# Macaron block: expert feed-forward, attention, then a second expert feed-forward

A Trainium2 kernel in raw Bass, and a series of changes to it. Each change is traced through the code, then its result is given.

The kernel runs a gated eight-expert feed-forward, multi-head attention and a second gated feed-forward, with PE doing every matrix product into PSUM banks such as `psX`, `psS`, `psP` and `psO`, each used as a pair. ACT applies Relu and Exp and drains banks, DVE does statistics, row maxima, splits and reductions, Pool computes low-order parts, and DMA queues move weights and reshaped rows. The attention walks the batches through `bodies`, each batch as quads of `STEPS` = 16 steps, and `side_steps` interleaves projections for later quads and the maxima of the next quad with the scores of the current one. Every engine has its own program, and all order between engines comes from named semaphores with counted thresholds.

## The inputs

The reference program's inputs, by name, type and shape:

~~~text
L0_attn_x: float32 [8, 512, 128]
L0_attn_Wq: float32 [128, 1024]
L0_attn_bq: float32 [1024]
L0_attn_Wk: float32 [128, 64]
L0_attn_bk: float32 [64]
L0_attn_Wv: float32 [128, 64]
L0_attn_bv: float32 [64]
L0_attn_Wo: float32 [1024, 128]
L0_attn_bo: float32 [128]
L0_ffn_gate_w: float32 [128, 8]
L0_ffn_gate_b: float32 [8]
L0_ffn_w1: float32 [8, 128, 128]
L0_ffn_b1: float32 [8, 128]
L0_ffn_w2: float32 [8, 128, 128]
L0_ffn_b2: float32 [8, 128]
L0_ffn_w3: float32 [8, 128, 128]
L0_ffn_b3: float32 [8, 128]
~~~

## The kernel

This version passes the check below. Parts that the changes do not touch are left out, as marked.

~~~python
from contextlib import ExitStack
import concourse.bass as bass
from concourse import mybir
F32 = mybir.dt.float32
F32R = mybir.dt.float32r
ALU = mybir.AluOpType
ACT = mybir.ActivationFunctionType
AX = mybir.AxisListType
P = 128
EPS = 1e-5
def wait(engine, semaphore, value):
    if isinstance(value, int) and value <= 0:
        return
    engine.wait_ge(semaphore, value)
def at(start, count=1):
    return slice(start, start + count) if isinstance(start, int) else bass.ds(start, count)
def macaron_kernel(nc, x, Wq, bq, Wk, bk, Wv, bv, Wo, bo, gate_w, gate_b, w1, b1, w2, b2, w3, b3, out):
    B, S, D = x.shape
    E = gate_w.shape[1]
    DK = Wk.shape[1]
    H = Wq.shape[1] // DK
    TPB = S // P
    NT = B * TPB
    NCH = H * DK // P
    SLOT = 32
    GROUPS = B // TPB
    QUADS = H // TPB
    HPQ = H // QUADS
    STEPS = HPQ * TPB
    SCALE = float(DK) ** -0.5
    assert D == P and E == 8 and DK == 64 and TPB == 4 and HPQ == 4
    with ExitStack() as ctx:
        def sb(name, shape, dt=F32):
            return ctx.enter_context(nc.sbuf_tensor(name, shape, dt))
        def bank(name):
            return ctx.enter_context(nc.psum_tensor(name, [P, 512], F32))
        def sem(name):
            return ctx.enter_context(nc.semaphore(name))
# ... lines 39 to 73 left out
        VB = t2[:, 1, :].rearrange("p (j d) -> p j d", j=TPB)
# ... lines 75 to 80 left out
        wd = nc.dram_tensor("wd", [E, B, TPB, P], F32, kind="Internal").ap()
# ... lines 82 to 84 left out
        def small(k):
            return wb1[:, 5 + k // 2, 256 * (k % 2):256 * (k % 2 + 1)].rearrange("p (t e) -> p t e", e=E)
        pt, ta, tb, oh1, oh2, wtok = (small(k) for k in range(6))
        brow = wb1[0:ROWS, 4, 0:P]
        QA = sb("QA", [P, QUADS, HPQ, S], F32R)
        QB = sb("QB", [P, QUADS, HPQ, S], F32R)
        XA = sb("XA", [P, 2, S], F32R)
        KA = sb("KA", [P, S], F32R)
        KB = sb("KB", [P, S], F32R)
# ... lines 94 to 100 left out
        rzd = nc.dram_tensor("rzd", [2, 2, 2, S], F32, kind="Internal").ap()
        OT = sb("OT_xnT", [P, NCH, S])
        PT = picksT[:, :, :, :].rearrange("p u b t -> p (u b t)").rearrange("p (n s) -> p n s", s=S)
        PD = 4
# ... lines 105 to 111 left out
        OZ = wb1
        xh = QB[:, 0:2, :, :].rearrange("p u h s -> p (u h) s")
        xl = QB[:, 2:4, :, :].rearrange("p u h s -> p (u h) s")
        def xnT(f, b):
            return PT[:, b % PD, :] if f else OT[:, b, :]
# ... lines 117 to 149 left out
        F = [ffn_sems(0), ffn_sems(1)]
# ... lines 151 to 172 left out
        def x0_use(b, idx):
            return X0_START + X0_PER_B * b + idx
        def x1_use(b, idx):
            return X1_PER_B * b + idx
# ... lines 177 to 186 left out
        def x0_of_k(b):
            return 0 if isinstance(b, int) and b == 0 else x0_use(b - 1, 4)
        def x0_of_v(b):
            return 3 if isinstance(b, int) and b == 0 else x0_use(b - 1, 5)
        def x1_of_xt(b):
            return 0 if isinstance(b, int) and b == 0 else x1_use(b - 1, 3)
# ... lines 193 to 197 left out
        def x1_of_op(b):
            return x1_use(b, 5) if isinstance(b, int) and b == B - 1 else x1_use(b + 1, 1)
        def x1_of_yt(b):
            return x1_use(b, 6) if isinstance(b, int) and b == B - 1 else x1_use(b + 1, 2)
        X1_ALL = X1_PER_B * B
        LAG = 3
        def side_steps(i, n, has_prev, has_next):
            todo = []
            if i or has_prev:
                if n == 6:
                    todo.append(("reciprocals", None))
            if i < 2 or has_next:
                qb, qi = (0, i + 2) if i < 2 else (1, i - 2)
                for ch, steps in ((0, (3, 4, 5, 6, 7)), (1, (7, 8, 9, 10, 15) if i == 1 else (8, 9, 10, 11, 15))):
                    if n == steps[0]:
                        todo.append(("q", (qb, qi, ch)))
                    if n == steps[1]:
                        todo.append(("q_high", (qb, qi, ch)))
                    if n in steps[2:4]:
                        todo.append(("q_low", (qb, qi, ch, steps.index(n) - 2)))
                    if n == steps[4]:
                        todo.append(("q_copy", (qb, qi, ch)))
            if i == 1 and has_next:
                todo += {7: [("x_normal", None)], 9: [("x_turn", None)], 10: [("x_turned", None)], 11: [("x_low", None)],
                         12: [("k", None)], 13: [("k_high", None)], 14: [("k_low", None)]}.get(n, [])
            if i == 2 and has_next:
                todo += {0: [("v", None)], 1: [("v_bias", None)]}.get(n, [])
            if i < QUADS - 1 or has_next:
                for k in range(STEPS):
                    if k * 13 // STEPS == n:
                        todo.append(("max", k))
                if n == 13:
                    todo.append(("max_row", None))
            if (i or has_prev) and n in (13, 14):
                todo.append(("scale", n - 13))
            if has_prev and i == 1:
                todo += {0: [("out", 0)], 1: [("out", 1)], 2: [("out", 2)], 3: [("out", 3)],
                         4: [("y_bias", None)], 6: [("y_back", None)], 7: [("add_y", None)]}.get(n, [])
            return todo
        def before(b, i, n, steps):
            if n >= steps:
                return b, i, n - steps
            return (b, i - 1, n - steps + STEPS) if i else (b - 1, QUADS - 1, n - steps + STEPS)
# ... lines 241 to 256 left out
        PARTS = [slice(0, NT // 2), slice(NT // 2, NT), slice(0, TPB), slice(TPB, NT), slice(0, NT - TPB), slice(NT - TPB, NT)]
        def bodies(engine, body):
            body(0, False, True)
            with engine.Fori(1, B - 1) as b:
                body(b, True, True)
            body(B - 1, True, False)
        @block.sync
        def _(sp):
# ... lines 265 to 286 left out
            def weights_out(f):
                s = F[f]
                for g in range(GROUPS):
                    sp.wait_ge(s["wT_ready"], g + 1)
                    for j in range(TPB):
                        sp.dma_start(wd[:, TPB * g:TPB * (g + 1), j, :], wT[SLOT * j:SLOT * j + E, TPB * g:TPB * (g + 1), :]
# ... lines 293 to 323 left out
            def attention():
                sp.wait_ge(s_wl, 4)
                sp.dma_start(wos[:, :, :], Wo.rearrange("(c p) n -> p c n", p=P)).then_inc(s_wo, 16)
                place_max_row(0, 0)
                def body(b, has_prev, has_next):
                    for i in range(QUADS):
                        if i:
                            send_sums(b, i - 1)
                        elif has_prev:
                            send_sums(b - 1, QUADS - 1)
                        if i + 1 < QUADS:
                            place_max_row(b, i + 1)
                        elif has_next:
                            place_max_row(b + 1, 0)
# ... lines 338 to 347 left out
        def _(pool):
            pool.memset(ident[:, :], 0.0).then_inc(s_id0, 1)
            pool.wait_ge(s_id0, 1)
            pool.affine_select(out=ident[:, :], in_=ident[:, :], compare_op=ALU.not_equal, fill=1.0, base=0,
# ... lines 352 to 357 left out
            def exp_low(b, i, n):
                N = STEPS * (QUADS * b + i) + n
# ... lines 360 to 385 left out
            def pads():
                pool.memset(indp[:, :, :], 0.0)
                pool.memset(wp, 0.0).then_inc(s_pads, 1)
            def experts(f):
                s = F[f]
                def split2(e, m):
                    pool.wait_ge(s["h2_high"], m + 1)
                    pool.tensor_tensor(h2l[:, e % 2, :], t2[:, e % 2, :], h2h[:, e % 2, :].bitcast(F32), ALU.subtract
                                       ).then_inc(s["h2_ready"], 1)
                def body(b):
                    for e in range(E):
                        split2(e, E * b + e)
                with pool.Fori(0, B) as b:
                    body(b)
                pool.wait_ge(s["h2_ready"], B * E)
                pool.memset(VB, 0.0).then_inc(s["VB_zeroed"], 1)
            def add_update(b):
                pool.wait_ge(s_uc, b)
                xb = xs[:, TPB * b:TPB * (b + 1), :].rearrange("p j d -> p (j d)")
                pool.tensor_tensor(xb, xb, wb1[:, b - 1, :], ALU.add).then_inc(s_u, 1)
            def attention():
# ... lines 407 to 411 left out
                for i in range(2):
                    for ch in range(2):
                        q_copy(0, i, ch)
                def body(b, has_prev, has_next):
                    for i in range(QUADS):
                        for n in range(STEPS):
                            if n % TPB != TPB - 1:
                                exp_low(b, i, n)
                            for stage, arg in side_steps(i, n, has_prev, has_next):
                                if stage == "q_copy":
                                    q_copy(b + arg[0], *arg[1:])
                                elif stage == "x_low":
                                    xa_low(b + 1)
# ... lines 425 to 434 left out
        def _(pe):
            pe.wait_ge(s_id, 1)
            pe.wait_ge(s_rows, 16 * 7)
            pe.transpose(psP[0][:, 0:ROWS], brow[:, :], ident[0:ROWS, 0:ROWS]).then_inc(s_bt, 1)
            def product(out, layer, e, high, low):
                pe.matmul(out, whi[:, layer, e, :], high, start=True, stop=False)
                pe.matmul(out, whi[:, layer, e, :], low, start=False, stop=False)
                return pe.matmul(out, wlo[:, layer, e, :], high, start=False, stop=True)
            def layer1(s, e, m, b):
                wait(pe, s["relu1_done"], m - 1)
                product(psS[e % 2][:, :], 0, e, xh[:, at(b), :].rearrange("p o s -> p (o s)"),
                        xl[:, at(b), :].rearrange("p o s -> p (o s)")).then_inc(s["l1_done"], 1)
            def layer2(s, e, m):
                pe.wait_ge(s["h1_ready"], m + 1)
                wait(pe, s["relu2_done"], m - 1)
                product(psP[e % 2][:, :], 1, e, h1h[:, e % 2, :], h1l[:, e % 2, :]).then_inc(s["l2_done"], 1)
            def layer3(s, e, m):
                pe.wait_ge(s["h2_ready"], m + 1)
                pe.wait_ge(s["l3_bank_free"], m + 1)
                product(psO[e % 2][:, :], 2, e, h2h[:, e % 2, :], h2l[:, e % 2, :]).then_inc(s["l3_done"], 1)
            def gate(f):
                s = F[f]
                def turn_x(b):
                    pe.wait_ge(s["xn_done"], TPB * (b + 1))
                    wait(pe, s["xnT_ready"], b - 1)
                    for j in range(TPB):
                        mm = pe.transpose(psS[b % 2][:, P * j:P * (j + 1)], xn[:, b % 2, j, :], ident[:, :])
                    mm.then_inc(s["xn_transposed"], 1)
                def logits(b):
                    if f == 0 and b == 0:
# ... lines 465 to 470 left out
                for stage, arg in gate_steps(f):
                    if stage == "turn":
# ... lines 473 to 477 left out
                        pending = arg
                    elif pending is not None and stage in ("bias", "weights", "stats", "reciprocals"):
                        logits(pending)
                        pending = None
                    if stage == "probs":
# ... lines 483 to 485 left out
                        for j in range(TPB):
                            mm = pe.transpose(psX[arg][:, P * j:P * (j + 1)], prs[:, arg, P * j:P * (j + 1)], ident[:, :])
                        mm.then_inc(s["probs_transposed"], 1)
                    elif stage == "picks":
                        pe.wait_ge(s["picked"], arg + 1)
                        if arg == 1:
                            pe.wait_ge(s["relu2_done"], 2)
                        elif f == 0:
                            pe.wait_ge(s_bc, 1)
                        for src, bank in ((indp, psX[arg]), (wp, psP[arg])):
                            for q in range(TPB):
                                b = TPB * arg + q
                                mm = pe.transpose(bank[:, P * q:P * (q + 1)],
                                                  src[:, TPB * b:TPB * (b + 1), :].rearrange("p t e -> p (t e)"), ident[:, :])
                            mm.then_inc(s["picks_transposed"], 1)
                    elif stage == "layer1":
                        if arg == 0:
                            pe.wait_ge(s["x_low"], 1)
                            if f == 0:
                                pe.wait_ge(s_wl, 1)
                        if arg < 2:
                            pe.wait_ge(s["xnT_ready"], B - 1 + arg)
                        layer1(s, arg, arg, 0)
                    elif stage == "layer2":
                        if f == 0:
                            pe.wait_ge(s_wl, 2)
                        if arg == 0:
                            pe.wait_ge(s["wT_ready"], 1)
                        layer2(s, arg, arg)
                    elif stage == "end_weigh":
                        for n in range(STEPS - LAG, STEPS):
                            weigh(B - 1, QUADS - 1, n)
                    elif stage == "out":
                        for k in arg:
                            out_proj(B - 1, k)
                    elif stage == "y_back":
                        y_back(B - 1)
                pe.wait_ge(s["indT_ready"], 1)
                pe.matmul(psX[0][:, 0:NT * E], ones[:, :], wtok[:, :, :].rearrange("p t e -> p (t e)"), start=True, stop=True
                          ).then_inc(s["picks_transposed"], 1)
            def experts(f):
                s = F[f]
                if f == 0:
                    pe.wait_ge(s_wl, 3)
                pe.wait_ge(s["x_low"], B)
                pe.wait_ge(s["wT_ready"], GROUPS)
                def body(b, has_next):
                    for e in range(E):
                        m = E * b + e
                        if e + 4 < E or has_next:
                            layer1(s, (e + 4) % E, m + 4, b if e + 4 < E else b + 1)
                        if e + 2 < E or has_next:
                            layer2(s, (e + 2) % E, m + 2)
                        layer3(s, e, m)
                body(0, True)
                with pe.Fori(1, B - 1) as b:
                    body(b, True)
                body(B - 1, False)
            def update(f):
                s = F[f]
                pe.wait_ge(s["v_ready"], 1)
                pe.wait_ge(s["wsum_done"], 1)
                pe.transpose(psX[0][:, 0:P], vrep[:, :, :].rearrange("p j e -> p (j e)"), ident[:, :]).then_inc(s["v_transposed"], 1)
                pe.wait_ge(s["VB_ready"], 1)
                for b in range(B - 3 if f == 0 else B):
                    apply_update(f, b)
# ... lines 552 to 561 left out
            def x_turn(b):
                pe.wait_ge(s_axn, b + 1)
                wait(pe, s_x1d, x1_of_xt(b))
                for j in range(TPB):
                    mm = pe.transpose(X1[:, P * j:P * (j + 1)], xn[:, 0, j, :], ident[:, :])
                mm.then_inc(s_x1f, 1)
            def k_proj(b):
                wait(pe, s_x1d, x1_of_xt(b) + 1)
                wait(pe, s_x0d, x0_of_k(b))
                pe.matmul(X0[:, :], wks[:, :], xaT, start=True, stop=True).then_inc(s_x0f, 1)
            def v_proj(b):
                bank = x0_bank(x0_of_v(b))
                if bank is X0:
                    wait(pe, s_x0d, x0_of_v(b))
                for j in range(TPB):
                    mm = pe.matmul(bank[:, DK * j:DK * (j + 1)], xaT[:, P * j:P * (j + 1)], wvs[:, :], start=True, stop=True)
                mm.then_inc(s_x0f, 1)
            def q_proj(b, i, ch):
                c = 2 * i + ch
                bank = x0_bank(x0_of_q(b, i, ch))
                if bank is X0:
                    wait(pe, s_x0d, x0_of_q(b, i, ch))
                if ch == 0:
                    pe.wait_ge(s_xal, b + 1)
                cols = slice(P * c, P * (c + 1))
                pe.matmul(bank[:, :], wqhi[:, cols], XA[:, 0, :], start=True, stop=False)
                pe.matmul(bank[:, :], wqhi[:, cols], XA[:, 1, :], start=False, stop=False)
                pe.matmul(bank[:, :], wqlo[:, cols], XA[:, 0, :], start=False, stop=True).then_inc(s_x0f, 1)
            def scores_for_max(b, i, k):
                g = QUADS * b + i
                if k in (0, STEPS // 2):
                    wait(pe, s_x0d, x0_of_q(b, i, 2 * k // STEPS) + 1)
                if k == 0:
                    if i == 0:
                        pe.wait_ge(s_khi, b + 1)
                wait(pe, s_max, STEPS * g + k - 1)
                h, j = k // TPB, k % TPB
                pe.matmul(psS[k % 2][:, :], QA[:, i, h, P * j:P * (j + 1)], (KAn if i == 0 else KA)[:, :], start=True, stop=True
                          ).then_inc(s_s, 1)
            def turn_max(b, i):
                pe.wait_ge(s_max, STEPS * (QUADS * b + i + 1))
                wait(pe, s_x1d, x1_of_mt(b, i))
                pe.transpose(X1[0:STEPS, 0:P], mx[:, i % 2, :], ident[:, :]).then_inc(s_x1f, 1)
            def scores(b, i, n):
                g = QUADS * b + i
                N = STEPS * g + n
                h, t = n // TPB, n % TPB
                if n == 0:
                    pe.wait_ge(s_mrow, 16 * (g + 1))
                    pe.wait_ge(s_qdup, 2 * (g + 1))
                    if i == 0:
                        pe.wait_ge(s_ksw, b + 1)
                wait(pe, s_exp, N - 1)
                ps = psP[n % 2][:, :]
                pe.matmul(ps, KA[:, P * t:P * (t + 1)], QA[:, i, h, :], start=True, stop=False)
                pe.matmul(ps, KB[:, P * t:P * (t + 1)], QB[:, i, h, :], start=False, stop=True).then_inc(s_st, 1)
            def weigh(b, i, n):
                N = STEPS * (QUADS * b + i) + n
                h, t = n // TPB, n % TPB
                if t == 0:
                    wait(pe, s_oz, HPQ * (QUADS * b + i) + h - 1)
                if n == 0 and i == 0:
                    pe.wait_ge(s_vsw, b + 1)
                    if isinstance(b, int) and b == 0:
                        pe.wait_ge(s_x0d, X0_START)
                if t == TPB - 1:
                    wait(pe, s_lod, HPQ * (QUADS * b + i) + h + 1)
                else:
                    wait(pe, s_lop, (TPB - 1) * (HPQ * (QUADS * b + i) + h) + t + 1)
                vh, vl = (v[:, t, h % 2:h % 2 + 2, :].rearrange("p u d -> p (u d)") for v in (Vh, Vl))
                ps = psO[h % 2][:, :]
                pe.matmul(ps, vh, Ph[:, n % PD, :], start=(t == 0), stop=False)
                pe.matmul(ps, vl, Ph[:, n % PD, :], start=False, stop=False)
                pe.matmul(ps, vh, Pl[:, n % PD, :], start=False, stop=(t == TPB - 1)).then_inc(s_pv, 1)
            def out_proj(b, k):
                if k == 0:
                    wait(pe, s_x1d, x1_of_op(b))
                    pe.wait_ge(s_wo, 16)
                pe.wait_ge(s_sc, QUADS * b + k + 1)
                for c in (2 * k, 2 * k + 1):
                    mm = pe.matmul(X1[:, :], wos[:, c, :], OT[:, c, :], start=(c == 0), stop=(c == NCH - 1))
                if c == NCH - 1:
                    mm.then_inc(s_x1f, 1)
            def y_back(b):
                wait(pe, s_x1d, x1_of_yt(b))
                for j in range(TPB):
                    mm = pe.transpose(X1[:, P * j:P * (j + 1)], yT[:, P * j:P * (j + 1)], ident[:, :])
                mm.then_inc(s_x1f, 1)
            def attention():
                pe.wait_ge(s_wa, 16 * 4)
# ... lines 652 to 660 left out
                for k in range(STEPS):
                    scores_for_max(0, 0, k)
                    if k == 1:
                        q_proj(0, 1, 0)
                    elif k == 3:
                        v_proj(0)
                    elif k == 5:
                        q_proj(0, 1, 1)
                turn_max(0, 0)
                def body(b, has_prev, has_next):
                    for i in range(QUADS):
                        for n in range(STEPS):
                            late = before(b, i, n, LAG) if n >= LAG or i or has_prev else None
                            if late and n == 0:
                                weigh(*late)
                            scores(b, i, n)
                            if n and ("max_row", None) in side_steps(i, n - 1, has_prev, has_next):
                                turn_max(*((b, i + 1) if i + 1 < QUADS else (b + 1, 0)))
                            for stage, arg in side_steps(i, n, has_prev, has_next):
                                nb, ni = (b, i + 1) if i + 1 < QUADS else (b + 1, 0)
                                if stage == "out":
                                    out_proj(b - 1, arg)
                                elif stage == "y_back":
                                    y_back(b - 1)
                                elif stage == "q":
                                    q_proj(b + arg[0], arg[1], arg[2])
                                elif stage == "x_turn":
                                    x_turn(b + 1)
                                elif stage == "k":
                                    k_proj(b + 1)
                                elif stage == "v":
                                    v_proj(b + 1)
                                elif stage == "max":
                                    scores_for_max(nb, ni, arg)
                            if late and n:
                                weigh(*late)
                bodies(pe, body)
            gate(0)
            experts(0)
            update(0)
            attention()
            gate(1)
            experts(1)
            update(1)
        @block.scalar
        def _(act):
            def relu1(s, e, m):
                act.wait_ge(s["l1_done"], m + 1)
                wait(act, s["h1_ready"], m - 1)
                act.activation(t1[:, e % 2, :], psS[e % 2][:, :], ACT.Relu, bias=bcol[:, R_B1 + e:R_B1 + e + 1]
                               ).then_inc(s["relu1_done"], 1)
            def relu2(s, e, m):
                act.wait_ge(s["l2_done"], m + 1)
                wait(act, s["h2_ready"], m - 1)
                act.activation(t2[:, e % 2, :], psP[e % 2][:, :], ACT.Relu, bias=bcol[:, R_B2 + e:R_B2 + e + 1]
                               ).then_inc(s["relu2_done"], 1)
                wait(act, s["l3_done"], m - 1)
                act.wait_ge(s["relu2_done"], m + 1)
                act.copy(h2h[:, e % 2, :], t2[:, e % 2, :]).then_inc(s["h2_high"], 1)
            def wq_high():
                act.copy(wqhi[:, :], wraw[3]).then_inc(s_wh, 1)
# ... lines 722 to 724 left out
            def gate(f):
                s = F[f]
                for stage, arg in gate_steps(f):
                    if stage == "turn":
# ... lines 729 to 732 left out
                        act.copy(xh[:, arg, :], psS[arg % 2][:, :])
                        act.copy(xnT(f, arg), psS[arg % 2][:, :]).then_inc(s["xnT_ready"], 1)
                    elif stage == "picks":
                        if f == 0:
                            act.wait_ge(s_wl, 2)
                        else:
                            act.wait_ge(s["x_low"], B - 1 + arg)
                        act.wait_ge(s["picks_transposed"], 2 * arg + 2)
                        act.copy(wT[:, TPB * arg:TPB * (arg + 1), :].rearrange("p b t -> p (b t)"), psP[arg][:, :]
                                 ).then_inc(s["wT_ready"], 1)
                    elif stage == "layer1":
                        if arg == 0:
# ... lines 745 to 750 left out
                    elif stage == "root":
                        root(arg)
                        if f == 0 and arg == 0:
                            act.wait_ge(s_bt, 1)
                            act.copy(bcol[:, :], psP[0][:, 0:ROWS]).then_inc(s_bc, 1)
                    elif stage == "exp":
                        act.wait_ge(s["logits_biased"], arg + 1)
# ... lines 758 to 763 left out
            def experts(f):
                s = F[f]
                def body(b, has_next):
                    for e in range(E):
                        m = E * b + e
                        if e + 4 < E or has_next:
                            relu1(s, (e + 4) % E, m + 4)
                        if e + 2 < E or has_next:
                            relu2(s, (e + 2) % E, m + 2)
                body(0, True)
                with act.Fori(1, B - 1) as b:
                    body(b, True)
                body(B - 1, False)
# ... lines 777 to 782 left out
            def k_high(b):
                wait(act, s_x0f, x0_of_k(b) + 1)
                wait(act, s_ksw, b)
                if not (isinstance(b, int) and b == 0):
                    act.wait_ge(s_s, STEPS * (QUADS * (b - 1) + 1))
# ... lines 788 to 797 left out
            def exponent(b, i, n):
                N = STEPS * (QUADS * b + i) + n
                act.wait_ge(s_st, N + 1)
                wait(act, s_pv, N - PD + 1)
                act.activation(PT[:, n % PD, :], psP[n % 2][:, :], ACT.Exp, scale=SCALE)
                act.activation(Ph[:, n % PD, :], psP[n % 2][:, :], ACT.Exp, scale=SCALE).then_inc(s_exp, 1)
            def take_head(b, i, h):
                act.wait_ge(s_pv, TPB * (H * b + HPQ * i + h + 1))
# ... lines 806 to 813 left out
            def attention():
# ... lines 815 to 826 left out
                root(3)
                def body(b, has_prev, has_next):
                    for i in range(QUADS):
                        for n in range(STEPS):
                            exponent(b, i, n)
                            for stage, arg in side_steps(i, n, has_prev, has_next):
                                if stage == "q_high":
                                    q_high(b + arg[0], *arg[1:])
                                elif stage == "x_turned":
                                    x_turned(b + 1)
                                elif stage == "k_high":
                                    k_high(b + 1)
                                elif stage == "y_bias":
                                    y_bias(b - 1)
                            if n % TPB == LAG and (n > LAG or i or has_prev):
                                hb, hi, hn = before(b, i, n, LAG + 1)
                                take_head(hb, hi, hn // TPB)
# ... lines 844 to 851 left out
        def _(dve):
# ... lines 853 to 870 left out
            def tile_stats(b):
                for j in range(TPB):
                    ins = dve.bn_stats(stats[:, at(TPB * b + j), :].rearrange("p o k -> p (o k)"),
                                       xs[:, at(TPB * b + j), :].rearrange("p o d -> p (o d)"))
                return ins
            def moments(k):
                t = PARTS[k]
                ln_link(dve.tensor_tensor(mean[:, t], stats[:, t, 1], stats[:, t, 4], ALU.add))
                ln_link(dve.tensor_tensor(mdif[:, t], stats[:, t, 1], stats[:, t, 4], ALU.subtract))
                ln_link(dve.tensor_tensor(var[:, t], stats[:, t, 2], stats[:, t, 5], ALU.add))
                ln_link(dve.tensor_tensor(sq[:, t], mdif[:, t], mdif[:, t], ALU.mult))
                ln_link(dve.tensor_scalar(var[:, t], var[:, t], 1.0 / D, EPS, ALU.mult, ALU.add))
                ln_link(dve.tensor_scalar(mean[:, t], mean[:, t], 0.5, None, ALU.mult))
                dve.scalar_tensor_tensor(out=var[:, t], in0=sq[:, t], scalar=0.25, in1=var[:, t], op0=ALU.mult, op1=ALU.add
                                         ).then_inc(s_var, 1)
            def split1(s, e, m):
                dve.wait_ge(s["relu1_done"], m + 1)
                wait(dve, s["l2_done"], m - 1)
                dve.tensor_copy(h1h[:, e % 2, :], t1[:, e % 2, :]).then_inc(s["h1_high"], 1)
# ... lines 890 to 892 left out
            def invert(k):
                dve.wait_ge(s_std, k + 1)
                ln_link(dve.reciprocal(rstd[:, PARTS[k]], std[:, PARTS[k]]))
            def gate(f):
# ... lines 897 to 919 left out
                def choose(g):
# ... lines 921 to 942 left out
                    link(dve.tensor_tensor(wtok[:, t, :], indp[:, t, 0:E], pt[:, t, :], ALU.mult))
                    dve.tensor_copy(wp[:, t, 0:E], wtok[:, t, :]).then_inc(s["picked"], 1)
                for stage, arg in gate_steps(f):
                    if stage == "stats":
# ... lines 947 to 985 left out
                for g in range(GROUPS):
                    dve.wait_ge(s["picks_transposed"], 2 * g + 1)
                    dve.tensor_copy(indT[:, TPB * g:TPB * (g + 1), :].rearrange("p b t -> p (b t)"), psX[g][:, :]
                                    ).then_inc(s["indT_ready"], 1)
                dve.wait_ge(s["picks_transposed"], 2 * GROUPS + 1)
                dve.tensor_reduce(wsum[:, :], psX[0][:, 0:NT * E].rearrange("p (t e) -> p e t", e=E), AX.X, ALU.add
                                  ).then_inc(s["wsum_done"], 1)
            def experts(f):
                s = F[f]
                if f == 0:
                    dve.wait_ge(s_bc, 1)
                dve.tensor_scalar(nb3[:, :], bcol[:, R_B3:R_B3 + E], -1.0, None, ALU.mult).then_inc(s["l3_bank_free"], 2)
                dve.wait_ge(s["l3_bank_free"], 2)
                for m in range(2, 4):
                    split1(s, m, m)
                def body(b, slot, last):
                    for e in range(E):
                        if e + 4 < E or not last:
                            split1(s, (e + 4) % E, E * b + e + 4)
                        if isinstance(b, int) and b == 0:
                            if e % 2 == 0:
                                dve.wait_ge(s_wbf[e // 2], 16 * (f + 1))
                        elif e == 0:
                            dve.wait_ge(s["wb_loaded"], 16 * b)
                        dve.wait_ge(s["l3_done"], E * b + e + 1)
                        z = psO[e % 2][:, :]
                        dve.scalar_tensor_tensor(out=z, in0=z, scalar=nb3[:, e:e + 1], in1=wbs[slot][:, e, :], op0=ALU.max,
                                                 op1=ALU.mult, accum_out=vacc[:, e, at(b)]
                                                 ).then_inc(s["l3_bank_free"], 1)
                body(0, 0, False)
                body(1, 1, False)
                with dve.Fori(1, B // 2 - 1) as c:
                    for slot in range(2):
                        body(2 * c + slot, slot, False)
                body(B - 2, 0, False)
                body(B - 1, 1, True)
            def update(f):
                s = F[f]
                count = [0]
                def link(ins):
                    count[0] += 1
                    ins.then_inc(s["v_chain"], 1)
                    dve.wait_ge(s["v_chain"], count[0])
                dve.wait_ge(s["l3_bank_free"], 2 + B * E)
                dve.wait_ge(s["wsum_done"], 1)
                link(dve.tensor_reduce(vv[:, 0, :], vacc[:, :, :], AX.X, ALU.add))
                link(dve.tensor_tensor(vv[:, 1, :], bcol[:, R_B3:R_B3 + E], wsum[:, :], ALU.mult))
                link(dve.tensor_tensor(vv[:, 0, :], vv[:, 0, :], vv[:, 1, :], ALU.add))
                dve.tensor_scalar(vrep[:, :, 0:E], vv[:, 0:1, :].to_broadcast([P, TPB, E]), 0.5, None, ALU.mult
                                  ).then_inc(s["v_ready"], 1)
                dve.wait_ge(s["v_transposed"], 1)
                dve.wait_ge(s["VB_zeroed"], 1)
                for j in range(TPB):
                    ins = dve.tensor_copy(VB[SLOT * j:SLOT * (j + 1), j, :], psX[0][SLOT * j:SLOT * (j + 1), 0:P])
                ins.then_inc(s["VB_ready"], 1)
                for b in range(1 if f == 0 else B):
                    dve.wait_ge(s["update_done"], b + 1)
                    xb = xs[:, TPB * b:TPB * (b + 1), :].rearrange("p j d -> p (j d)")
                    dve.tensor_tensor(xb, xb, update_banks[b % len(update_banks)][:, :], ALU.add).then_inc(s["x_updated"], 1)
            def x_normal(b):
                wait(dve, s_x1f, 0 if isinstance(b, int) and b == 0 else x1_of_xt(b - 1) + 1)
                for j in range(TPB):
                    t = at(TPB * b + j)
                    ins = dve.tensor_scalar(xn[:, 0, j, :], xs[:, t, :].rearrange("p o d -> p (o d)"), mean[:, t], rstd[:, t],
                                            ALU.subtract, ALU.mult)
                ins.then_inc(s_axn, 1)
            def k_low(b):
                dve.wait_ge(s_khi, b + 1)
                dve.scalar_tensor_tensor(out=KBn, in0=X0[0:DK, :], scalar=bcol[0:DK, R_BK:R_BK + 1], in1=KAn[0:DK, :],
                                         op0=ALU.add, op1=ALU.subtract).then_inc(s_x0d, 1)
            def v_bias(b):
                wait(dve, s_x0f, x0_of_v(b) + 1)
                wait(dve, s_vsw, b)
                dve.tensor_tensor(Vn, x0_bank(x0_of_v(b))[:, 0:TPB * DK].rearrange("p (j d) -> p j d", j=TPB),
                                  bvb[:, :].unsqueeze(1).to_broadcast([P, TPB, DK]), ALU.add).then_inc(s_x0d, 1)
            def q_low(b, i, ch, r):
                c = 2 * i + ch
                wait(dve, s_qhi, 2 * (QUADS * b + i) + ch + 1)
                rows = slice(DK * r, DK * (r + 1))
                ins = dve.scalar_tensor_tensor(out=QA[DK:2 * DK, i, 2 * ch + r, :], in0=x0_bank(x0_of_q(b, i, ch))[rows, :],
                                               scalar=bcol[rows, R_BQ + c:R_BQ + c + 1], in1=QA[0:DK, i, 2 * ch + r, :],
                                               op0=ALU.add, op1=ALU.subtract)
                if r == 1:
                    ins.then_inc(s_x0d, 1)
            def row_max(b, i, k):
                dve.wait_ge(s_s, STEPS * (QUADS * b + i) + k + 1)
                dve.tensor_reduce(mx[:, i % 2, k:k + 1], psS[k % 2][:, :], AX.X, ALU.max).then_inc(s_max, 1)
            def max_turned(b, i):
                wait(dve, s_x1f, x1_of_mt(b, i) + 1)
                wait(dve, s_mrow, 16 * (QUADS * b + i))
                dve.tensor_copy(mT, X1[0:STEPS, 0:P]).then_inc(s_x1d, 1)
            def switch_keys(b):
                wait(dve, s_st, H * TPB * b)
                wait(dve, s_x0d, x0_of_k(b) + 1)
                dve.tensor_copy(KA[:, :], KAn[:, :])
                dve.tensor_copy(KB[0:DK, :], KBn).then_inc(s_ksw, 1)
            def switch_values(b):
                wait(dve, s_pv, H * TPB * b)
                wait(dve, s_x0d, x0_of_v(b) + 1)
                for u in (0, 2):
                    ins = dve.tensor_copy(Vh[:, :, u, :], Vn)
# ... lines 1087 to 1101 left out
            def scale(b, i, par):
                g = QUADS * b + i
                slot = HPQ * (i % 2)
                if par == 0:
                    wait(dve, s_rzb, 32 * (g + 1))
                    if i == 0 and not (isinstance(b, int) and b == 0):
                        dve.wait_ge(s_x1f, x1_of_op(b - 1) + 1)
                rows = slice(DK * par, DK * (par + 1))
# ... lines 1110 to 1112 left out
                    ins.then_inc(s_sc, 1)
            def add_y(b):
                wait(dve, s_x1f, x1_of_yt(b) + 1)
                xb = xs[:, at(TPB * b, TPB), :]
                dve.tensor_tensor(xb, xb, X1[:, :].rearrange("p (j d) -> p j d", j=TPB), ALU.add).then_inc(s_x1d, 1)
            def attention():
                dve.wait_ge(F[0]["x_updated"], 1)
                tile_stats(0).then_inc(s_stats, 1)
                dve.wait_ge(s_stats, 3)
                moments(2)
                invert(2)
                x_normal(0)
                def updated_stats(b):
                    dve.wait_ge(s_u, b)
                    return tile_stats(b)
                for b in range(1, TPB - 1):
                    updated_stats(b)
                k_low(0)
                updated_stats(TPB - 1)
                updated_stats(TPB)
                for r in range(2):
                    q_low(0, 0, 0, r)
                for k in range(STEPS):
                    row_max(0, 0, k)
                    if k == 1:
                        for r in range(2):
                            q_low(0, 0, 1, r)
                    elif k in (3, 4):
                        updated_stats(TPB + k - 2)
                    elif k == 6:
                        updated_stats(TPB + 3).then_inc(s_stats, 1)
                    elif k == 8:
                        dve.wait_ge(s_stats, 4)
                        moments(3)
                    elif k == 9:
                        v_bias(0)
                max_turned(0, 0)
                switch_keys(0)
                for r in range(2):
                    q_low(0, 1, 0, r)
                invert(3)
                for r in range(2):
                    q_low(0, 1, 1, r)
                switch_values(0)
                def body(b, has_prev, has_next):
                    for i in range(QUADS):
                        for n in range(STEPS):
                            if n % TPB == 0 and (n or i or has_prev):
                                exp_low(*before(b, i, n, 1))
                            if i == 0 and n == LAG and has_prev:
                                switch_values(b)
                            for stage, arg in side_steps(i, n, has_prev, has_next):
                                nb, ni = (b, i + 1) if i + 1 < QUADS else (b + 1, 0)
                                pb, pi = (b, i - 1) if i else (b - 1, QUADS - 1)
                                if stage == "reciprocals":
                                    reciprocals(pb, pi)
                                elif stage == "scale":
                                    scale(pb, pi, arg)
                                elif stage == "add_y":
                                    add_y(b - 1)
                                elif stage == "q_low":
                                    q_low(b + arg[0], *arg[1:])
                                elif stage == "x_normal":
                                    x_normal(b + 1)
                                elif stage == "k_low":
                                    k_low(b + 1)
                                elif stage == "v_bias":
                                    v_bias(b + 1)
                                elif stage == "max":
                                    row_max(nb, ni, arg)
                                elif stage == "max_row":
                                    max_turned(nb, ni)
                                    if i == 1 and has_prev:
                                        tile_stats(b - 1)
                    if has_next:
                        switch_keys(b + 1)
# ... lines 1189 to 1196 left out
_INS = ["L0_attn_x", "L0_attn_Wq", "L0_attn_bq", "L0_attn_Wk", "L0_attn_bk", "L0_attn_Wv", "L0_attn_bv", "L0_attn_Wo",
        "L0_attn_bo", "L0_ffn_gate_w", "L0_ffn_gate_b", "L0_ffn_w1", "L0_ffn_b1", "L0_ffn_w2", "L0_ffn_b2", "L0_ffn_w3",
        "L0_ffn_b3"]
def kernel(**inputs):
# ... lines 1201 to 1206 left out
    for name in _INS:
        a = _np.ascontiguousarray(inputs[name])
        arrays[f"in_{name}"] = a
        args.append(nc.dram_tensor(f"in_{name}", a.shape, _mybir.dt.from_np(a.dtype), kind="ExternalInput").ap())
    shape = inputs["L0_attn_x"].shape
    args.append(nc.dram_tensor("out_0", shape, _mybir.dt.float32, kind="ExternalOutput").ap())
# ... lines 1213 to 1216 left out
~~~

## The check

Each version is built for the chip and then run in the instruction-level simulator with its race detector on. The run must end, and the outputs must be finite and agree with the reference within bounds. A version can fail by a data race (a PSUM bank conflict among them), a semaphore race, a deadlock, NaN or inf, wrong values, a read of memory that it has not written, or a refusal by the build. The simulator fills memory that was never written with NaN and refuses most reads of bytes that still belong to an earlier tile.

## Change 1, to the kernel above

~~~diff
--- before.py
+++ after.py
@@ -509,8 +509,8 @@
                     elif stage == "layer2":
                         if f == 0:
                             pe.wait_ge(s_wl, 2)
-                        if arg == 0:
-                            pe.wait_ge(s["wT_ready"], 1)
+                            if arg == 0:
+                                pe.wait_ge(s_bc, 1)
                         layer2(s, arg, arg)
                     elif stage == "end_weigh":
                         for n in range(STEPS - LAG, STEPS):
@@ -520,7 +520,16 @@
                             out_proj(B - 1, k)
                     elif stage == "y_back":
                         y_back(B - 1)
-                pe.wait_ge(s["indT_ready"], 1)
+                pe.wait_ge(s["relu1_done"], 4)
+                pe.wait_ge(s["relu2_done"], 2)
+                pe.wait_ge(s["picked"], 1)
+                for src, banks in ((indp, psS), (wp, psP)):
+                    for b in range(B):
+                        q = b % TPB
+                        mm = pe.transpose(banks[b // TPB][:, P * q:P * (q + 1)],
+                                          src[:, TPB * b:TPB * (b + 1), :].rearrange("p t e -> p (t e)"), ident[:, :])
+                        if q == TPB - 1:
+                            mm.then_inc(s["picks_transposed"], 1)
                 pe.matmul(psX[0][:, 0:NT * E], ones[:, :], wtok[:, :, :].rearrange("p t e -> p (t e)"), start=True, stop=True
                           ).then_inc(s["picks_transposed"], 1)
             def experts(f):
@@ -528,6 +537,7 @@
                 if f == 0:
                     pe.wait_ge(s_wl, 3)
                 pe.wait_ge(s["x_low"], B)
+                pe.wait_ge(s["indT_ready"], GROUPS)
                 pe.wait_ge(s["wT_ready"], GROUPS)
                 def body(b, has_next):
                     for e in range(E):
@@ -622,8 +632,6 @@
                     wait(pe, s_oz, HPQ * (QUADS * b + i) + h - 1)
                 if n == 0 and i == 0:
                     pe.wait_ge(s_vsw, b + 1)
-                    if isinstance(b, int) and b == 0:
-                        pe.wait_ge(s_x0d, X0_START)
                 if t == TPB - 1:
                     wait(pe, s_lod, HPQ * (QUADS * b + i) + h + 1)
                 else:
~~~

The change adds `indp` and `wp` transposes into `psS` and `psP` at the end of PE's gate, and removes, moves or replaces waits on `wT_ready`, `indT_ready` and `s_x0d`. Two things are to be checked: whether `psX[0]` and `psP[0]` are drained into `indT` and `wT` before PE overwrites them, and whether each `picks_transposed` threshold is reached only after the write its reader needs.

In the `picks` stage for group 0, PE transposes `wp` into `psP[0]`, and ACT copies the bank into `wT` and raises only `wT_ready`. The removed `pe.wait_ge(s["wT_ready"], 1)` made `layer2` for arg 0, which writes `psP[0]` with `start=True`, wait for that copy. The replacement `s_bc` comes from the earlier copy into `bcol`. The remaining `h1_ready` wait goes back to `relu1`, which reads `psS`, and `split1`, which reads `t1`; neither needs `psP[0]` drained. The `relu2_done` threshold is -1 and is skipped. PE's next `wT_ready` wait is in `experts`, so no printed wait keeps `layer2` from writing the bank while ACT reads it: a PSUM collision.

For `picks_transposed`, the picks add 2 * GROUPS and the new loops another 2 * GROUPS before the `ones` matmul. DVE's `2 * GROUPS + 1` threshold for `wsum` passes on a `psS` transpose, ahead of that matmul. This second fault, like the lost `indT_ready` guard on `psX[0]`, lies after the `gate_steps` loop, so `layer2` meets its fault first.

Verdict: it fails with a data race.

Result: the version failed with a data race.

~~~text
PsumBankConflict: PSUM bank conflict (core 0): PE WRITE(psP0) and the earlier Activation READ(psP0) both use PSUM bank 2, partitions 0-31, and nothing orders them: the earlier instruction is Activation instruction #24 and engine PE is only synchronized with Activation instructions through #22. Two engines may not access one 2048-byte PSUM bank within the same 32-partition quadrant at the same time, reads included and whether or not their bytes overlap (here partitions 0-127 on Activation and 0-127 on PE): the bank is one single-ported RAM per partition and the hardware does not arbitrate. On trn2 the NEFF runs to completion and NRT reports TRAINIUM_NC_ERROR_TYPE_PSUM_COLLISION (NRT_EXEC_COMPLETED_WITH_ERR, code 1004), a colliding read can return corrupted data and a colliding Activation or DVE write is mostly dropped; measured for every pairing of a PE write, an Activation read or write and a DVE read or write in one block, clean across quadrants and across banks. Order the two with a semaphore wait, or put them on different banks. (neuron-cc's scheduler fences such pairs, in a pass concourse does not run; Tile serializes the accesses to each PSUM bank.)
[cut]
~~~

## Change 2, to the kernel above

~~~diff
--- before.py
+++ after.py
@@ -594,6 +594,8 @@
                 if k == 0:
                     if i == 0:
                         pe.wait_ge(s_khi, b + 1)
+                    elif i == 1:
+                        pe.wait_ge(s_ksw, b + 1)
                 wait(pe, s_max, STEPS * g + k - 1)
                 h, j = k // TPB, k % TPB
                 pe.matmul(psS[k % 2][:, :], QA[:, i, h, P * j:P * (j + 1)], (KAn if i == 0 else KA)[:, :], start=True, stop=True
@@ -673,7 +675,8 @@
                             late = before(b, i, n, LAG) if n >= LAG or i or has_prev else None
                             if late and n == 0:
                                 weigh(*late)
-                            scores(b, i, n)
+                            if n:
+                                scores(b, i, n)
                             if n and ("max_row", None) in side_steps(i, n - 1, has_prev, has_next):
                                 turn_max(*((b, i + 1) if i + 1 < QUADS else (b + 1, 0)))
                             for stage, arg in side_steps(i, n, has_prev, has_next):
@@ -692,6 +695,10 @@
                                     v_proj(b + 1)
                                 elif stage == "max":
                                     scores_for_max(nb, ni, arg)
+                                    if n == 0 and arg == 0:
+                                        scores(b, i, n)
+                            if n == 0 and not (i < QUADS - 1 or has_next):
+                                scores(b, i, n)
                             if late and n:
                                 weigh(*late)
                 bodies(pe, body)
~~~

The change issues `scores(b, i, 0)` after the first `scores_for_max` of step 0 and gives `scores_for_max` an `s_ksw` wait when `i == 1`. Two things are to be checked: whether `s_ksw` can reach `b + 1` without work that PE issues after that wait, and whether `scores(b, i, 0)` is issued exactly once in every quad, the last included.

The new wait needs `switch_keys(b)`, which waits for `s_st` at H * TPB * b and the drain by `k_low(b)`. H * TPB equals QUADS * STEPS, exactly the scores of batches 0 to b - 1, all issued earlier on PE. For b >= 1, `k_proj(b)` runs in quad 1, step 12 of batch b - 1. The maxima that DVE takes before `switch_keys(b)` use `scores_for_max(b, 0, k)` and `turn_max(b, 0)` from that batch's last quad. For b = 0 these stand in PE's prologue. Nothing PE issues behind the wait is needed, and `KA` is written before it is read.

At n == 0 `side_steps` yields k = 0 and k = 1, and `arg == 0` admits one. It yields them under `i < QUADS - 1 or has_next`; the separate call tests the negation, true only in the last quad of batch B - 1. Each quad issues step 0 once, so `s_st` gains 16 per quad. The preceding `scores_for_max` needs `s_max` at 16 * g - 1, for next-quad index g; `row_max` on the current quad supplies it and `q_low` the `s_x0d` drain, both in the quad before or, for batch 0's quad 0, in DVE's prologue, so the reordering closes no circle.

Verdict: it passes the check.

Result: the version passed the check.

## Change 3, to the kernel above

~~~diff
--- before.py
+++ after.py
@@ -1034,7 +1034,6 @@
                 dve.tensor_scalar(vrep[:, :, 0:E], vv[:, 0:1, :].to_broadcast([P, TPB, E]), 0.5, None, ALU.mult
                                   ).then_inc(s["v_ready"], 1)
                 dve.wait_ge(s["v_transposed"], 1)
-                dve.wait_ge(s["VB_zeroed"], 1)
                 for j in range(TPB):
                     ins = dve.tensor_copy(VB[SLOT * j:SLOT * (j + 1), j, :], psX[0][SLOT * j:SLOT * (j + 1), 0:P])
                 ins.then_inc(s["VB_ready"], 1)
@@ -1125,10 +1124,9 @@
                 def updated_stats(b):
                     dve.wait_ge(s_u, b)
                     return tile_stats(b)
-                for b in range(1, TPB - 1):
+                for b in range(1, TPB):
                     updated_stats(b)
                 k_low(0)
-                updated_stats(TPB - 1)
                 updated_stats(TPB)
                 for r in range(2):
                     q_low(0, 0, 0, r)
@@ -1141,15 +1139,16 @@
                         updated_stats(TPB + k - 2)
                     elif k == 6:
                         updated_stats(TPB + 3).then_inc(s_stats, 1)
-                    elif k == 8:
+                    elif k == 7:
                         dve.wait_ge(s_stats, 4)
                         moments(3)
                     elif k == 9:
                         v_bias(0)
+                    elif k == 11:
+                        for r in range(2):
+                            q_low(0, 1, 0, r)
                 max_turned(0, 0)
                 switch_keys(0)
-                for r in range(2):
-                    q_low(0, 1, 0, r)
                 invert(3)
                 for r in range(2):
                     q_low(0, 1, 1, r)
~~~

The change drops DVE's `VB_zeroed` wait and, in the attention prologue, issues `updated_stats(TPB - 1)`, `moments(3)` and `q_low(0, 1, 0, r)` earlier. Two things are to be checked: whether `s_u` can reach `TPB - 1` without depending on `k_low(0)`, and whether Pool's memset of `VB` is ordered before DVE's copies into `VB`.

`updated_stats(TPB - 1)` waits for `s_u` at 3. Pool raises it in `add_update`, whose only wait is `s_uc`, while `k_low(0)` raises `s_x0d`; the printed lines show no dependence between them. DVE's `attention` opens on `F[0]["x_updated"]`, which its own `update(0)` posts, so the other place is reached first.

`VB` is `t2[:, 1, :]`. Pool waits for `h2_ready` at B * E, then issues `pool.memset(VB, 0.0)`, which raises only `VB_zeroed`. DVE reaches its `VB` copies through `l3_bank_free` at 2 + B * E, `wsum_done`, its own chain and `v_transposed`. The last bank comes from PE's last `layer3`, which needs `h2_ready` at B * E. That proves Pool's final `split2` done, one instruction short of the memset. `v_transposed` follows `v_ready` and `wsum_done`, neither of which names Pool.

With the `VB_zeroed` wait gone, the memset and the four block copies write the same bytes unordered. The memset may erase blocks already copied, and `VB_ready` lets PE read `VB` regardless.

Verdict: it fails with a data race.

Result: the version failed with a data race.

~~~text
RaceCondition: Single-core race (core 0)
WRITE(t2) without proper synchronization with prior op WRITE(t2) which is Pool instruction #85, but this WRITE is only synchronized with Pool instructions through #84.
Prior Instruction I-467 :  PL Memset wait:S[f0_h2_ready]>=64 out=[dt.float32@t2_set+512:[[1024, 128], [1, 512]]] mode=Const constant=0  update:S[f0_VB_zeroed]++1
Current Instruction I-7204 : DVE TensorCopy wait:S[f0_v_transposed]>=1 out=[dt.float32@t2_set+512:[[1024, 32], [1, 128]]] in=[dt.float32@psX0_set:[[512, 32], [1, 128]]] 
~~~

## Change 4, on top of change 2

~~~diff
--- before.py
+++ after.py
@@ -520,7 +520,16 @@
                             out_proj(B - 1, k)
                     elif stage == "y_back":
                         y_back(B - 1)
-                pe.wait_ge(s["indT_ready"], 1)
+                pe.wait_ge(s["relu1_done"], 4)
+                pe.wait_ge(s["relu2_done"], 2)
+                pe.wait_ge(s["picked"], 1)
+                for src, banks in ((indp, psS), (wp, psP)):
+                    for b in range(B):
+                        q = b % TPB
+                        mm = pe.transpose(banks[b // TPB][:, P * q:P * (q + 1)],
+                                          src[:, TPB * b:TPB * (b + 1), :].rearrange("p t e -> p (t e)"), ident[:, :])
+                        if q == TPB - 1:
+                            mm.then_inc(s["picks_transposed"], 1)
                 pe.matmul(psX[0][:, 0:NT * E], ones[:, :], wtok[:, :, :].rearrange("p t e -> p (t e)"), start=True, stop=True
                           ).then_inc(s["picks_transposed"], 1)
             def experts(f):
@@ -528,6 +537,7 @@
                 if f == 0:
                     pe.wait_ge(s_wl, 3)
                 pe.wait_ge(s["x_low"], B)
+                pe.wait_ge(s["indT_ready"], GROUPS)
                 pe.wait_ge(s["wT_ready"], GROUPS)
                 def body(b, has_next):
                     for e in range(E):
@@ -594,8 +604,6 @@
                 if k == 0:
                     if i == 0:
                         pe.wait_ge(s_khi, b + 1)
-                    elif i == 1:
-                        pe.wait_ge(s_ksw, b + 1)
                 wait(pe, s_max, STEPS * g + k - 1)
                 h, j = k // TPB, k % TPB
                 pe.matmul(psS[k % 2][:, :], QA[:, i, h, P * j:P * (j + 1)], (KAn if i == 0 else KA)[:, :], start=True, stop=True
@@ -624,8 +632,6 @@
                     wait(pe, s_oz, HPQ * (QUADS * b + i) + h - 1)
                 if n == 0 and i == 0:
                     pe.wait_ge(s_vsw, b + 1)
-                    if isinstance(b, int) and b == 0:
-                        pe.wait_ge(s_x0d, X0_START)
                 if t == TPB - 1:
                     wait(pe, s_lod, HPQ * (QUADS * b + i) + h + 1)
                 else:
~~~

The change adds `indp` and `wp` transposes into `psS` and `psP` at the end of PE's gate, moves the `indT_ready` wait into `experts`, and drops the `s_ksw` and `s_x0d` waits. Two things are to be checked: whether `KA` is written before `scores_for_max(b, 1, 0)` reads it, and whether each `picks_transposed` threshold is reached only after the write its reader needs.

In the version it starts from, `scores_for_max(b, 1, 0)` runs ahead of `scores(b, 0, 0)` and carried its own `s_ksw` wait. That wait is removed. For b >= 1 its `s_max` threshold and the drain of q(b, 1, 0) are posted in the last quad of batch b - 1, before `switch_keys(b)`, so the `KA` read is unordered. PE reaches this only in `attention()`, after `gate(0)`.

The picks add 2 * GROUPS to `picks_transposed`, so thresholds 2 * g + 1 and 2 * arg + 2 still follow their writes. The new loops add 2 * GROUPS more, and `2 * GROUPS + 1` for `wsum` now passes before the `ones` matmul.

That matmul writes `psX[0]`, which DVE copies into `indT` for g = 0 before it reaches `wsum`. The copy stands after DVE's whole `gate_steps` loop. PE's replacement waits are `relu1_done`, `relu2_done` and `picked`; ACT raises two and `choose` the third, none requiring the copy. The `indT_ready` wait now comes in `experts`, after the matmul. PE can write `psX[0]` while DVE reads it, a PSUM collision.

Verdict: it fails with a data race.

Result: the version failed with a data race.

~~~text
PsumBankConflict: PSUM bank conflict (core 0): PE WRITE(psX0) and the earlier DVE READ(psX0) both use PSUM bank 6, partitions 0-31, and nothing orders them: the earlier instruction is DVE instruction #150 and engine PE is only synchronized with DVE instructions through #149. Two engines may not access one 2048-byte PSUM bank within the same 32-partition quadrant at the same time, reads included and whether or not their bytes overlap (here partitions 0-127 on DVE and 0-127 on PE): the bank is one single-ported RAM per partition and the hardware does not arbitrate. On trn2 the NEFF runs to completion and NRT reports TRAINIUM_NC_ERROR_TYPE_PSUM_COLLISION (NRT_EXEC_COMPLETED_WITH_ERR, code 1004), a colliding read can return corrupted data and a colliding Activation or DVE write is mostly dropped; measured for every pairing of a PE write, an Activation read or write and a DVE read or write in one block, clean across quadrants and across banks. Order the two with a semaphore wait, or put them on different banks. (neuron-cc's scheduler fences such pairs, in a pass concourse does not run; Tile serializes the accesses to each PSUM bank.)
[cut]
~~~
